# A change to a kernel

A Trainium2 kernel in raw Bass. Each change is traced through the code before it is run; then its result is given, and at the end why.

## The inputs

From the reference program:

~~~python
kernel_name = 'mk_gnn_resnorm_d2_gnn_r8_799a5f'
~~~

The reference program's inputs, by name, type and shape:

~~~text
x: float32 [6250, 48]
src: int32 [200000]
dst: int32 [200000]
edge_attr_40: float32 [200000, 40]
edge_weight: float32 [200000]
node_type_119: int32 [6250]
node_vec: float32 [6250]
L0_gnn_Wq: float32 [4, 48, 48]
L0_gnn_gq: float32 [4, 48]
L0_gnn_bq: float32 [4, 48]
L0_gnn_Wk: float32 [4, 48, 48]
L0_gnn_gk: float32 [4, 48]
L0_gnn_bk: float32 [4, 48]
L0_gnn_Wm: float32 [4, 48, 48]
L0_gnn_Wu: float32 [4, 96, 48]
L0_gnn_go: float32 [4, 48]
L0_gnn_bo: float32 [4, 48]
L0_gnn_F1W: float32 [40, 48]
L0_gnn_F1b: float32 [48]
L0_gnn_F2W: float32 [48, 48]
L0_gnn_F2b: float32 [48]
L0_gnn_gn: float32 [48]
L0_gnn_bn: float32 [48]
L0_gnn_emb: float32 [119, 32]
L0_gnn_adapt: float32 [32, 32]
~~~

## The kernel

This version passes the check below. Parts that the changes do not touch are left out, as marked.

~~~python
from contextlib import ExitStack
import concourse.bass as bass
from concourse import mybir
F32 = mybir.dt.float32
I32 = mybir.dt.int32
BF16 = mybir.dt.bfloat16
ALU = mybir.AluOpType
ACT = mybir.ActivationFunctionType
AX = mybir.AxisListType.X
P = 128
N = 6250
E = 200000
H = 48
RBF = 40
L = 4
GF = 32
NELEM = 119
NB = (N + P) // P
NN = NB * P
T = 1568
S = P * T
TC = 28
PAIRS = T // TC // 2
ROW = 44
C_CW, C_DST, C_SRC = 40, 41, 42
ST = 50
# ... lines 27 to 32 stand in the diff
CUT = 6.0
PI = 3.14159265358979
class Chain:
    def __init__(self, eng, sem, base=0):
        self.eng, self.sem, self.base, self.k = eng, sem, base, 0
    def link(self, ins):
        self.k += 1
        ins.then_inc(self.sem, 1)
        self.eng.wait_ge(self.sem, self.base + self.k)
    def end(self, ins):
        self.k += 1
        ins.then_inc(self.sem, 1)
    def last(self, per):
        assert self.k == per, (self.k, per)
def flat(ap):
    return ap.rearrange("p a b -> p (a b)")
def build(nc, a):
    root = ExitStack()
    with root:
        def sb(name, shape, dt=F32, ctx=root):
            return ctx.enter_context(nc.sbuf_tensor(name, shape, dt))
        def sem(name, ctx=root):
            return ctx.enter_context(nc.semaphore(name))
        def cleared(sems):
            with nc.Block() as block:
                @block.gpsimd
                def _(pool):
                    for s in sems:
                        nc.gpsimd.sem_clear(s)
        def two(name, ctx=root):
            return [sem(f"{name}{h}", ctx) for h in range(2)]
        bank = [root.enter_context(nc.psum_tensor(f"bank{i}", [P, 512], F32)) for i in range(8)]
        edges = nc.dram_tensor("edges_by_src", (S, ROW), F32, kind="Internal").ap()
        bydst = nc.dram_tensor("edges_by_dst", (S, 2), I32, kind="Internal").ap()
        fill = nc.dram_tensor("fill_rows", (S + NN, H), F32, kind="Internal").ap()
        state = nc.dram_tensor("state_rows", (S + P + 1, ST), F32, kind="Internal").ap()
        nodes = nc.dram_tensor("node_rows", (NN, 2 * H), F32, kind="Internal").ap()
        elems = nc.dram_tensor("element_rows", (NELEM, 2 * GF), F32, kind="Internal").ap()
        iota_f = sb("iota_f", [P, P])
        pidx = sb("pidx", [P, 1])
        ident = sb("ident", [P, P])
        ident_b = sb("ident_b", [P, P], BF16)
        before = sb("before", [P, P])
        after = sb("after", [P, P])
        ones = sb("ones", [P, P])
        iota_b = sb("iota_b", [P, P], BF16)
        count = [sb(f"count{k}", [P, NB]) for k in range(2)]
        first_i = sb("first_i", [P, NB], I32)
        last_i = [sb(f"last_i{k}", [P, NB], I32) for k in range(2)]
        zero_dma = sem("zero_dma")
        const_ready = sem("const_ready")
        const_chain = sem("const_chain")
        iota_done = sem("iota_done")
        with ExitStack() as ctx:
            iota_i = sb("iota_i", [P, P], I32, ctx)
            pidx_i = sb("pidx_i", [P, 1], I32, ctx)
            zeros = sb("zeros", [P, TC * H], F32, ctx)
            block = ctx.enter_context(nc.Block())
            @block.gpsimd
            def _(pool):
                nc.gpsimd.iota(iota_i[:, :], [[1, P]], base=0, channel_multiplier=0).then_inc(iota_done, 1)
                nc.gpsimd.iota(pidx_i[:, :], [[0, 1]], base=0, channel_multiplier=1).then_inc(iota_done, 1)
            @block.vector
            def _(dve):
                c = Chain(dve, const_chain)
                nc.vector.memset(zeros[:, :], 0.0).then_inc(const_ready, 1)
                dve.wait_ge(iota_done, 2)
                c.link(nc.vector.tensor_copy(iota_f[:, :], iota_i[:, :]))
                c.link(nc.vector.tensor_copy(pidx[:, :], pidx_i[:, :]))
                c.link(nc.vector.tensor_copy(iota_b[:, :], iota_f[:, :]))
                c.link(nc.vector.memset(ones[:, :], 1.0))
                for out, op in ((ident, ALU.is_equal), (ident_b, ALU.is_equal), (before, ALU.is_lt),
                                (after, ALU.is_gt)):
                    c.link(nc.vector.tensor_scalar(out[:, :], iota_f[:, :], pidx[:, 0:1], None, op))
            @block.sync
            def _(sp):
                sp.wait_ge(const_ready, 1)
                fill_v = fill[0:S, :].rearrange("(p t) f -> p (t f)", p=P)
                with sp.Fori(0, T // TC) as i:
                    sp.dma_start(fill_v[:, bass.ds(i * (TC * H), TC * H)], zeros[:, :]).then_inc(zero_dma, 16)
                sp.dma_start(state[S:S + P, :], zeros[:, 0:ST]).then_inc(zero_dma, 16)
                sp.dma_start(state[ZROW:ZROW + 1, :], zeros[0:1, 0:ST]).then_inc(zero_dma, 16)
                sp.wait_ge(zero_dma, 16 * (T // TC + 2))
        def sort(key):
            tag = "sd"[key]
            keys_in = a["dst_cols" if key else "src_cols"]
            other_in = a["src_cols" if key else "dst_cols"]
            with ExitStack() as sems_ctx, ExitStack() as clear_ctx, ExitStack() as ctx:
                def s_(name, shape, dt=F32):
                    return sb(f"{name}_{tag}", shape, dt, ctx)
                used = []
# ... lines 124 to 131 stand in the diff
                part_i = s_("part_i", [P, T], I32)
                lo_b = s_("lo_b", [P, T + RT], BF16)
                hi_b = s_("hi_b", [P, T + RT], BF16)
                w_all = s_("w_all", [P, T])
                w_tmp = s_("w_tmp", [P, T])
                half_pi = s_("half_pi", [P, 1])
                lo1 = [s_(f"lo1_{h}", [P, RT, P], BF16) for h in range(2)]
                hi1 = [s_(f"hi1_{h}", [P, RT, NB], BF16) for h in range(2)]
                lo1T = [s_(f"lo1T_{h}", [P, RT * P]) for h in range(2)]
                keyrow = [s_(f"keyrow_{h}", [P, RT * P], I32) for h in range(2)]
                seen = s_("seen", [P, RT + 1, NB])
                prod = s_("prod", [P, RT, NB])
# ... lines 144 to 382 stand in the diff
        sort(1)
        passes(nc, a, root, sb, sem, two, bank, (edges, bydst, fill, state, nodes, elems),
               (iota_f, pidx, ident, ones, count, first_i, last_i))
NGRP = (NB + 3) // 4
GATE_BANK = 10
def pass_sems(two, sem):
    names = ("row_landed", "fill_landed", "so_stored", "rows_used", "g_used", "qi_ready",
             "prod_done", "s_ready", "coef_ready", "v_done", "so_ready", "flags_ready", "cf_ready")
    d = {n: two(n) for n in names}
    for kind in ("init", "layer", "nbr"):
        d["g_landed", kind] = two(f"g_landed_{kind}")
        d["chain", kind] = sem(f"pass_chain_{kind}")
    return d
def passes(nc, a, root, sb, sem, two, bank, tabs, cst):
    edges, bydst, fill, state, nodes, elems = tabs
    iota_f, pidx, ident, ones, count, first_i, last_i = cst
    qnodes = nc.dram_tensor("source_rows", (NN, H), F32, kind="Internal").ap()
    NCH = T // TC
    srcf = sb("srcf", [P, T])
    same = sb("same", [P, T])
    logm = sb("logm", [P, T])
    hc = sb("hc", [P, NB, HC])
    g_all = sb("g_all", [P, 2, TC, 2 * H])
    pf_all = sb("pf_all", [P, 4, TC * H])
    x2 = g_all[:, :, :, :].rearrange("p a t f -> p (a t f)")
    sq_all = pf_all[:, :, :].rearrange("p a f -> p (a f)")
    ns = sb("ns", [P, NB, ST])
    ea = [sb(f"ea{h}", [P, TC, ROW]) for h in range(2)]
    pair_i = [sb(f"pair_i{h}", [P, TC, 2], I32) for h in range(2)]
# ... lines 412 to 459 left out
    PS = pass_sems(two, sem)
    xv96 = x2[:, 0:NB * 2 * H].rearrange("p (n f) -> p n f", f=2 * H)
    xv48 = x2[:, 0:NB * H].rearrange("p (n f) -> p n f", f=H)
    sem_rows = sem("setup_dma")
    setup_chain = sem("setup_chain")
    emb_ps = sem("emb_ps")
    emb_sb = sem("emb_sb")
    ee_dma = sem("ee_dma")
    ee_rows = sem("ee_rows")
    go, pe_go = sem("pool_go"), sem("pe_go")
    def root_site(name):
        return sem(f"var_{name}"), sem(f"std_{name}")
# ... lines 472 to 495 left out
    with ExitStack() as ctx:
# ... lines 497 to 503 left out
        block = ctx.enter_context(nc.Block())
# ... lines 505 to 522 left out
        def _(pe):
            pe.wait_ge(sem_rows, 160)
            nc.tensor.transpose(bank[0][0:GF, 0:NELEM], emb[0:NELEM, :], ident[0:NELEM, 0:NELEM]).then_inc(emb_ps, 1)
            pe.wait_ge(emb_sb, 1)
            nc.tensor.matmul(bank[1][0:NELEM, 0:GF], embT[:, 0:NELEM], adapt[:, :], start=True, stop=True
                             ).then_inc(emb_ps, 1)
        @block.gpsimd
        def _(pool):
            pool.wait_ge(ee_dma, 16)
            for j in range(NB):
                nc.gpsimd.indirect_dma_start(out=eg[:, j, :], out_offset=None, in_=elems,
                                             in_offset=bass.IndirectOffsetOnAxis(ap=typ[:, j:j + 1], axis=0)
                                             ).then_inc(ee_rows, 16)
        @block.vector
        def _(dve):
            c = Chain(dve, setup_chain)
            for h in range(2):
                for name in ("rows_used", "g_used", "qi_ready", "prod_done", "so_ready"):
                    nc.vector.sem_inc(PS[name][h], 1)
# ... lines 542 to 563 left out
    def publish(tag, run, src_rows, parts, sems):
# ... lines 565 to 568 left out
        with ExitStack() as ctx:
            block = ctx.enter_context(nc.Block())
            @block.sync
            def _(sp):
                for cols, values in parts:
                    sp.dma_start(node_v[:, :, cols], values).then_inc(table, 16)
                sp.dma_start(q_v, src_rows).then_inc(table, 16)
                sp.wait_ge(began, 16 * run + 16)
                sp.wait_ge(scattered, 16 * NB * run + 16 * NB)
                sp.dma_start(fill[0:S, :].rearrange("(p t) f -> p t f", p=P)[:, 0, :], q0[:, :]).then_inc(begun, 16)
                sp.wait_ge(begun, 16 * run + 16)
                nc.sync.sem_inc(go, 1)
            @block.gpsimd
            def _(pool):
                for j in range(NB):
                    nc.gpsimd.indirect_dma_start(
                        out=fill, out_offset=bass.IndirectOffsetOnAxis(ap=first_i[:, j:j + 1], axis=0),
                        in_=src_rows[:, j, :], in_offset=None).then_inc(scattered, 16)
                pool.wait_ge(table, 16 * n_dma * run + 16 * n_dma)
                nc.gpsimd.sem_inc(go, 1)
                nc.gpsimd.indirect_dma_start(
                    out=q0[:, :], out_offset=None, in_=qnodes,
                    in_offset=bass.IndirectOffsetOnAxis(ap=first_key[:, 0:1], axis=0)).then_inc(began, 16)
# ... lines 592 to 594 left out
    def edge_pass(kind, run):
        m = PS
        done = {"init": 0, "layer": run + 1, "nbr": L + 1}[kind]
# ... lines 598 to 829 left out
            def _(sp):
                sp.wait_ge(wanted, 1)
                sp.dma_start(prevf[1:P, :], lastf[0:P - 1, :]).then_inc(shifted, 16)
                sp.wait_ge(shifted, 16)
            @block.tensor
            def _(pe):
                pe.wait_ge(wanted, 2)
                nc.tensor.matmul(bank[0][0:H + 1, 0:P], ones[:, 0:H + 1], diag[:, :], start=True, stop=True
                                 ).then_inc(turned, 1)
# ... lines 839 to 865 left out
                def _(act):
                    act.wait_ge(chain, 2)
                    nc.scalar.activation(logm[:, :], logm[:, :], ACT.Ln)
    def finish(tag, run, key, sems):
        chain, parts, ps_ok, ex, fixed, sent, got = sems
        per = 12
# ... lines 872 to 890 left out
            def _(sp):
                sp.wait_ge(got, 16 * NB * run + 16 * NB)
                nc.sync.sem_inc(go, 1)
# ... lines 894 to 905 left out
            def _(act):
                act.wait_ge(parts, 4 * run + 2)
                nc.scalar.activation(arg[:, :], arg[:, :], ACT.Exp).then_inc(ex, 1)
                act.wait_ge(chain, per * run + 9)
                nc.scalar.activation(fa[:, :], fa[:, :], ACT.Exp).then_inc(ex, 1)
# ... lines 911 to 947 left out
        block = ctx.enter_context(nc.Block())
        @block.scalar
        def _(act):
            take_root(act, upd_root, 0, NB)
# ... lines 952 to 1015 left out
            def _(pe):
                pe.wait_ge(w_dma, 80 * l + 80)
                nc.tensor.sem_inc(pe_go, 1)
                nc.tensor.matmul(bank[4][OFF:OFF + H, 0:H], wmT[:, :], wub[:, :], start=True, stop=True
                                 ).then_inc(w_ok, 1)
                node_product(pe, None, None, l, H, wqk[:, :], 2 * H, xv96, qk_sems)
            @block.scalar
            def _(act):
                act.wait_ge(w_ok, l + 1)
                nc.scalar.copy(wu[OFF:OFF + H, :], bank[4][OFF:OFF + H, 0:H]).then_inc(w_sb, 1)
                node_product(None, act, None, l, H, None, 2 * H, xv96, qk_sems)
                take_root(act, qk_root, l, 2 * NB)
# ... lines 1028 to 1051 left out
            def _(pe):
                pe.wait_ge(lay_chain, 14 * l + 3)
                nc.tensor.sem_inc(pe_go, 1)
                node_product(pe, None, None, l, HC, wu[:, :], H, xv48, up_sems)
            @block.scalar
            def _(act):
                node_product(None, act, None, l, HC, None, H, xv48, up_sems)
                take_root(act, lay_root, l, NB)
# ... lines 1060 to 1077 left out
        block = ctx.enter_context(nc.Block())
        @block.sync
        def _(sp):
            sp.dma_start(xv48, a["x_nodes"]).then_inc(x_dma, 16)
            sp.wait_ge(mid_chain, 10)
            sp.dma_start(qnodes.rearrange("(n p) f -> p n f", p=P), xd).then_inc(r_dma, 16)
            sp.wait_ge(r_dma, 16)
        @block.scalar
        def _(act):
            take_root(act, mid_root, 0, NB)
            take_root(act, deg_root, 0, NB)
# ... lines 1089 to 1107 left out
        block = ctx.enter_context(nc.Block())
        @block.scalar
        def _(act):
            take_root(act, end_root, 0, NB)
        @block.vector
        def _(dve):
            c = Chain(dve, end_chain)
            c.link(nc.vector.tensor_tensor(xv48, ns[:, :, 0:H], xd, ALU.add))
            c.link(nc.vector.tensor_tensor(xv48, xv48, dis[:, :].unsqueeze(2).broadcast_to([P, NB, H]), ALU.mult))
            c.link(nc.vector.tensor_tensor(xv48, xv48, x1, ALU.add))
            layer_norm(c, end_root, 0, xv48, NB, sq_view(NB))
# ... lines 1119 to 1165 left out
~~~

## The check

Each version is built for the chip and then run in the instruction-level simulator with its race detector on. The run must end, and the outputs must be finite and agree with the reference within bounds. A version can fail by a data race, a semaphore race, a deadlock, NaN or inf, wrong values, a read of memory that it has not written, or a refusal by the build. The simulator fills memory that was never written with NaN and refuses most reads of bytes that still belong to an earlier tile. The race detector takes semaphore waits and drains, with what follows from them, as order. Queue order serves between TensorE's matmuls and transposes, except in the row-tile case below; on another engine it does not order a compute instruction's write after an earlier compute instruction's read, whatever the distance. It also counts as data races, when nothing orders them, two engines on one PSUM bank and 32-partition quadrant, reads included; two matmuls from different row tiles of one tiling mode into one bank and quadrant; and two Pool instructions in which different Q7 cores both read or both write the same 16 partitions, the cores being counted from each operand's start partition. A wait on an engine's compute instruction covers its earlier compute instructions. Most reads of SBUF or PSUM bytes last written under another tensor's name are refused, padding included.

## Change 1, to the kernel above

~~~diff
--- before.py
+++ after.py
@@ -27,6 +27,8 @@
 ZROW = S + P
 RT = 8
 RPAIRS = T // RT // 2
+RQ = 4
+RLOOPS = T // RT // RQ
 HC = 112
 OFF = 64
 BIG = 1e30
@@ -124,8 +126,8 @@
                 def m_(name):
                     used.append(sem(f"{name}_{tag}", sems_ctx))
                     return used[-1]
-                def mm_(name):
-                    return [m_(f"{name}{h}") for h in range(2)]
+                def mm_(name, k=2):
+                    return [m_(f"{name}{h}") for h in range(k)]
                 key_i = s_("key_i", [P, T], I32)
                 oth_i = s_("oth_i", [P, T], I32)
                 key_f = s_("key_f", [P, T])
@@ -144,239 +146,294 @@
                 junk = s_("junk", [P, P])
                 within = s_("within", [P, RT])
                 base = s_("base", [P, RT])
-                pos = [s_(f"pos_{h}", [P, RT], I32) for h in range(2)]
-                rows = [s_(f"rows_{h}", [P, RT, ROW if key == 0 else 2], F32 if key == 0 else I32)
-                        for h in range(2)]
+                pos = [s_(f"pos_{q}", [P, RT], I32) for q in range(RQ)]
+                rows = [s_(f"rows_{q}", [P, RT, ROW if key == 0 else 2], F32 if key == 0 else I32)
+                        for q in range(RQ)]
                 tot = s_("tot", [P, NB])
                 incl = s_("incl", [P, NB])
                 tmp = s_("tmp", [P, NB])
                 mask = s_("mask", [P, NB])
+                if key == 1:
+                    pairs = s_("pairs", [P, T, 2], I32)
+                    falls = s_("falls", [P, 1])
+                    unsorted_i = s_("unsorted_i", [P, 1], I32)
                 clear_ctx.callback(cleared, used)
                 loaded, prep, chain = m_("loaded"), m_("prep"), m_("chain")
                 hist_in, hist_out = mm_("hist_in"), m_("hist_out")
                 hot, hist, prefix = mm_("hot"), mm_("tile_counts"), m_("prefix")
                 seen_ok, got = mm_("seen_ok"), mm_("got")
                 turned, turned_sb = mm_("turned"), mm_("turned_sb")
-                row_dma, key_dma = mm_("row_dma"), mm_("key_dma")
-                sent = two(f"sent_{tag}")
-                keys_used, pos_ok, payload, rows_free = mm_("keys_used"), mm_("pos_ok"), mm_("payload"), mm_("rows_free")
-                go = m_("go")
+                row_dma, key_dma = mm_("row_dma", RQ), mm_("key_dma")
+                sent = [sem(f"sent_{tag}{q}") for q in range(RQ)]
+                keys_used, pos_ok = mm_("keys_used"), mm_("pos_ok", RQ)
+                payload, rows_free = mm_("payload", RQ), mm_("rows_free", RQ)
+                go, rank_chain = m_("go"), m_("rank_chain")
                 sine, wchain = m_("sine"), m_("wchain")
-                block = ctx.enter_context(nc.Block())
+                next_in, paired, falls_in = m_("next_in"), m_("paired"), m_("falls_in")
                 tile_counts = [bank[0], bank[1]]
                 got_ps = [bank[2], bank[3]]
                 turn_ps = [bank[4], bank[5]]
                 hist_ps = bank[6]
                 tot_ps = bank[7]
                 ea_v = a["edge_attr"].rearrange("(p t) f -> p t f", p=P)
-                @block.sync
-                def _(sp):
-                    sp.dma_start(key_i[:, :], keys_in[:, :]).then_inc(loaded, 16)
-                    sp.dma_start(oth_i[:, :], other_in[:, :]).then_inc(loaded, 16)
-                    sp.dma_start(w_tmp[:, :], a["edge_weight"][:, :]).then_inc(loaded, 16)
-                    krow = a["dst_rows" if key else "src_rows"]
-                    def load(i, h):
-                        sp.dma_start(keyrow[h][:, :],
-                                     krow[:, bass.ds((2 * i + h) * (RT * P), RT * P)].broadcast_to([P, RT * P])
-                                     ).then_inc(key_dma[h], 16)
+                def one_hot(h, c0):
+                    nc.vector.tensor_tensor(
+                        lo1[h][:, :, :], iota_b[:, :].unsqueeze(1).broadcast_to([P, RT, P]),
+                        lo_b[:, bass.ds(c0, RT)].unsqueeze(2).broadcast_to([P, RT, P]), ALU.is_equal)
+                    nc.vector.tensor_tensor(
+                        hi1[h][:, :, :], iota_b[:, 0:NB].unsqueeze(1).broadcast_to([P, RT, NB]),
+                        hi_b[:, bass.ds(c0, RT)].unsqueeze(2).broadcast_to([P, RT, NB]), ALU.is_equal
+                    ).then_inc(hist_in[h], 1)
+                with nc.Block() as block:
+                    @block.sync
+                    def _(sp):
+                        sp.dma_start(key_i[:, :], keys_in[:, :]).then_inc(loaded, 16)
+                        sp.dma_start(oth_i[:, :], other_in[:, :]).then_inc(loaded, 16)
+                        sp.dma_start(w_tmp[:, :], a["edge_weight"][:, :]).then_inc(loaded, 16)
+                        if key == 1:
+                            line = keys_in.rearrange("p t -> (p t)")
+                            last_row = (P - 1) * T
+                            sp.wait_ge(prep, 1)
+                            sp.dma_start(part_i[0:P - 1, :],
+                                         line[1:1 + last_row].rearrange("(p t) -> p t", t=T)).then_inc(next_in, 16)
+                            sp.dma_start(part_i[P - 1:P, 0:T - 1],
+                                         line[1 + last_row:S].rearrange("(p t) -> p t", p=1)).then_inc(next_in, 16)
+                            sp.wait_ge(paired, 1)
+                            sp.dma_start(bydst.rearrange("(p t) f -> p t f", p=P), pairs[:, :, :]
+                                         ).then_inc(next_in, 16)
+                            sp.wait_ge(next_in, 48)
+                    @block.scalar
+                    def _(act):
                         if key == 0:
-                            sp.dma_start(rows[h][:, :, 0:RBF], ea_v[:, bass.ds((2 * i + h) * RT, RT), :]
-                                         ).then_inc(row_dma[h], 16)
-                    for h in range(2):
-                        nc.sync.sem_inc(rows_free[h], 1)
-                        load(0, h)
-                    with sp.Fori(1, RPAIRS) as i:
+                            act.wait_ge(wchain, 9)
+                            nc.scalar.activation(w_all[:, :], w_all[:, :], ACT.Sin, bias=half_pi[:, 0:1],
+                                                 scale=-PI / CUT).then_inc(sine, 1)
+                        else:
+                            act.wait_ge(loaded, 48)
+                            nc.scalar.copy(pairs[:, :, 0], oth_i[:, :])
+                            nc.scalar.copy(pairs[:, :, 1], key_i[:, :]).then_inc(paired, 1)
+                    @block.tensor
+                    def _(pe):
+                        pe.wait_ge(prep, 1)
+                        nc.tensor.matmul(hist_ps[:, 0:NB], lo1[0][:, 0, :], hi1[0][:, 0, :], start=True, stop=False,
+                                         skip_group_check=True).then_inc(hist_out, 1)
+                        with pe.Fori(0, RPAIRS) as i:
+                            for h in range(2):
+                                pe.wait_ge(hist_in[h], i + 1)
+                                for j in range(RT):
+                                    ins = nc.tensor.matmul(hist_ps[:, 0:NB], lo1[h][:, j, :], hi1[h][:, j, :],
+                                                           start=False, stop=False, skip_group_check=True)
+                                ins.then_inc(hot[h], 1)
+                        pe.wait_ge(prep, 2)
+                        nc.tensor.matmul(hist_ps[:, 0:NB], lo1[0][:, 0, :], hi1[0][:, 0, :], start=False, stop=True,
+                                         skip_group_check=True).then_inc(hist_out, 1)
+                        pe.wait_ge(prep, 3)
+                        nc.tensor.matmul(tot_ps[:, 0:NB], ones[:, :], count[key][:, :], start=True, stop=True)
+                        nc.tensor.matmul(tot_ps[:, 64:64 + NB], after[:, :], count[key][:, :], start=True,
+                                         stop=True).then_inc(prefix, 1)
+                        if key == 1:
+                            pe.wait_ge(falls_in, 1)
+                            nc.tensor.matmul(tile_counts[0][:, 0:1], ones[:, :], falls[:, :], start=True, stop=True
+                                             ).then_inc(falls_in, 1)
+                    @block.vector
+                    def _(dve):
+                        c = Chain(dve, chain)
+                        w = Chain(dve, wchain)
+                        c.link(nc.vector.memset(half_pi[:, :], PI / 2))
+                        c.link(nc.vector.memset(lo_b[:, T:T + RT], 0.0))
+                        c.link(nc.vector.memset(hi_b[:, T:T + RT], 0.0))
+                        c.link(nc.vector.memset(lo1[0][:, 0, :], 0.0))
+                        if key == 1:
+                            c.link(nc.vector.memset(part_i[:, :], NN))
+                        nc.vector.memset(hi1[0][:, 0, :], 0.0).then_inc(prep, 1)
+                        dve.wait_ge(prep, 1)
+                        dve.wait_ge(loaded, 48)
+                        if key == 0:
+                            w.link(nc.vector.tensor_single_scalar(w_all[:, :], w_tmp[:, :], 0.5 / CUT, ALU.mult))
+                            w.link(nc.vector.tensor_copy(part_i[:, :], w_all[:, :]))
+                            w.link(nc.vector.tensor_copy(w_all[:, :], part_i[:, :]))
+                            w.link(nc.vector.scalar_tensor_tensor(w_all[:, :], w_all[:, :], -2 * CUT, w_tmp[:, :],
+                                                                  ALU.mult, ALU.add))
+                            w.link(nc.vector.scalar_tensor_tensor(w_all[:, :], w_all[:, :], -1.0, w_all[:, :],
+                                                                  ALU.mult, ALU.max))
+                            w.link(nc.vector.tensor_scalar(key_f[:, :], w_all[:, :], -1.0, 2 * CUT, ALU.mult, ALU.add))
+                            w.link(nc.vector.tensor_tensor(w_all[:, :], w_all[:, :], key_f[:, :], ALU.min))
+                            w.link(nc.vector.tensor_scalar(w_tmp[:, :], w_tmp[:, :], CUT, None, ALU.is_lt))
+                            w.link(nc.vector.tensor_scalar(w_all[:, :], w_all[:, :], 0.0, None, ALU.max))
+                        else:
+                            dve.wait_ge(next_in, 32)
+                            c.link(nc.vector.tensor_tensor(w_all[:, :], part_i[:, :], key_i[:, :], ALU.is_lt))
+                            nc.vector.tensor_reduce(falls[:, :], w_all[:, :], AX, ALU.add).then_inc(falls_in, 1)
+                            dve.wait_ge(falls_in, 2)
+                            c.link(nc.vector.tensor_copy(unsorted_i[:, :], tile_counts[0][:, 0:1]))
+                        c.link(nc.vector.tensor_copy(key_f[:, :], key_i[:, :]))
+                        c.link(nc.vector.tensor_single_scalar(part_i[:, :], key_i[:, :], P - 1, ALU.bitwise_and))
+                        c.link(nc.vector.tensor_copy(lo_b[:, 0:T], part_i[:, :]))
+                        c.link(nc.vector.tensor_single_scalar(part_i[:, :], key_i[:, :], 7, ALU.logical_shift_right))
+                        c.link(nc.vector.tensor_copy(hi_b[:, 0:T], part_i[:, :]))
+                        dve.wait_ge(hist_out, 1)
                         for h in range(2):
-                            sp.wait_ge(sent[h], 16 * RT * i)
-                            nc.sync.sem_inc(rows_free[h], 1)
-                            sp.wait_ge(keys_used[h], i)
-                            load(i, h)
-                    for h in range(2):
-                        sp.wait_ge(sent[h], 16 * RT * RPAIRS)
-                @block.scalar
-                def _(act):
-                    if key == 0:
-                        act.wait_ge(wchain, 9)
-                        nc.scalar.activation(w_all[:, :], w_all[:, :], ACT.Sin, bias=half_pi[:, 0:1],
-                                             scale=-PI / CUT).then_inc(sine, 1)
-                        act.wait_ge(wchain, 11)
-                    with act.Fori(0, RPAIRS) as i:
+                            nc.vector.sem_inc(hot[h], 1)
+                        with dve.Fori(0, RPAIRS) as i:
+                            for h in range(2):
+                                dve.wait_ge(hot[h], i + 1)
+                                one_hot(h, (2 * i + h) * RT)
+                        if key == 0:
+                            dve.wait_ge(sine, 1)
+                            w.link(nc.vector.tensor_scalar(w_all[:, :], w_all[:, :], 0.5, 0.5, ALU.mult, ALU.add))
+                            w.link(nc.vector.tensor_tensor(w_all[:, :], w_all[:, :], w_tmp[:, :], ALU.mult))
                         for h in range(2):
-                            c0 = (2 * i + h) * RT
-                            act.wait_ge(turned[h], i + 1)
-                            act.wait_ge(pos_ok[h], i + 1)
-                            nc.scalar.copy(lo1T[h][:, :], bank_bf(turn_ps[h])).then_inc(turned_sb[h], 1)
-                            act.wait_ge(rows_free[h], i + 1)
+                            dve.wait_ge(hot[h], RPAIRS + 1)
+                        c.link(nc.vector.memset(lo1[0][:, 0, :], 0.0))
+                        nc.vector.memset(hi1[0][:, 0, :], 0.0).then_inc(prep, 1)
+                        dve.wait_ge(hist_out, 2)
+                        nc.vector.tensor_copy(count[key][:, :], hist_ps[:, 0:NB]).then_inc(prep, 1)
+                        dve.wait_ge(prep, 3)
+                        dve.wait_ge(prefix, 1)
+                        c.link(nc.vector.tensor_copy(tot[:, :], tot_ps[:, 0:NB]))
+                        c.link(nc.vector.tensor_tensor_scan(incl[:, :], ones[:, 0:NB], tot[:, :], 0.0,
+                                                            ALU.mult, ALU.add))
+                        c.link(nc.vector.tensor_tensor(incl[:, :], incl[:, :], tot[:, :], ALU.subtract))
+                        c.link(nc.vector.tensor_tensor(seen[:, RT, :], incl[:, :], tot_ps[:, 64:64 + NB], ALU.add))
+                        c.link(nc.vector.tensor_single_scalar(mask[:, :], count[key][:, :], 0.0, ALU.is_gt))
+                        c.link(nc.vector.tensor_tensor(tmp[:, :], seen[:, RT, :], count[key][:, :], ALU.add))
+                        c.link(nc.vector.tensor_single_scalar(tmp[:, :], tmp[:, :], -1.0 - ZROW, ALU.add))
+                        c.link(nc.vector.tensor_tensor(tmp[:, :], tmp[:, :], mask[:, :], ALU.mult))
+                        c.link(nc.vector.tensor_single_scalar(tmp[:, :], tmp[:, :], float(ZROW), ALU.add))
+                        c.link(nc.vector.tensor_copy(last_i[key][:, :], tmp[:, :]))
+                        if key == 0:
+                            c.link(nc.vector.tensor_scalar(incl[:, :], iota_f[:, 0:NB], float(P), pidx[:, 0:1],
+                                                           ALU.mult, ALU.add))
+                            c.link(nc.vector.tensor_single_scalar(incl[:, :], incl[:, :], float(S), ALU.add))
+                            c.link(nc.vector.tensor_tensor(tmp[:, :], seen[:, RT, :], incl[:, :], ALU.subtract))
+                            c.link(nc.vector.tensor_tensor(tmp[:, :], tmp[:, :], mask[:, :], ALU.mult))
+                            c.link(nc.vector.tensor_tensor(tmp[:, :], tmp[:, :], incl[:, :], ALU.add))
+                            c.link(nc.vector.tensor_copy(first_i[:, :], tmp[:, :]))
+                def rank():
+                    with nc.Block() as block:
+                        rank_block(block)
+                def rank_block(block):
+                    @block.sync
+                    def _(sp):
+                        krow = a["dst_rows" if key else "src_rows"]
+                        def load(i, q):
+                            k = RQ * i + q
+                            sp.dma_start(keyrow[q % 2][:, :],
+                                         krow[:, bass.ds(k * (RT * P), RT * P)].broadcast_to([P, RT * P])
+                                         ).then_inc(key_dma[q % 2], 16)
                             if key == 0:
-                                act.wait_ge(row_dma[h], 16 * i + 16)
-                                nc.scalar.copy(rows[h][:, :, C_CW], w_all[:, bass.ds(c0, RT)])
-                                nc.scalar.copy(rows[h][:, :, C_DST].bitcast(I32), oth_i[:, bass.ds(c0, RT)])
-                                nc.scalar.copy(rows[h][:, :, C_SRC + 1], key_f[:, bass.ds(c0, RT)])
-                                nc.scalar.copy(rows[h][:, :, C_SRC].bitcast(I32),
-                                               key_i[:, bass.ds(c0, RT)]).then_inc(payload[h], 1)
-                            else:
-                                nc.scalar.copy(rows[h][:, :, 0], oth_i[:, bass.ds(c0, RT)])
-                                nc.scalar.copy(rows[h][:, :, 1], key_i[:, bass.ds(c0, RT)]).then_inc(payload[h], 1)
-                @block.gpsimd
-                def _(pool):
-                    out = edges if key == 0 else bydst
-                    with pool.Fori(0, RPAIRS) as i:
-                        for h in range(2):
-                            pool.wait_ge(pos_ok[h], i + 2)
-                            pool.wait_ge(payload[h], i + 1)
-                            nc.gpsimd.sem_inc(go, 1)
-                            for j in range(RT):
-                                nc.gpsimd.indirect_dma_start(
-                                    out=out[:, :], out_offset=bass.IndirectOffsetOnAxis(ap=pos[h][:, j:j + 1], axis=0),
-                                    in_=rows[h][:, j, :], in_offset=None).then_inc(sent[h], 16)
-                @block.tensor
-                def _(pe):
-                    pe.wait_ge(prep, 1)
-                    nc.tensor.matmul(hist_ps[:, 0:NB], lo1[0][:, 0, :], hi1[0][:, 0, :], start=True, stop=False,
-                                     skip_group_check=True).then_inc(hist_out, 1)
-                    with pe.Fori(0, RPAIRS) as i:
-                        for h in range(2):
-                            pe.wait_ge(hist_in[h], i + 1)
-                            for j in range(RT):
-                                ins = nc.tensor.matmul(hist_ps[:, 0:NB], lo1[h][:, j, :], hi1[h][:, j, :],
-                                                       start=False, stop=False, skip_group_check=True)
-                            ins.then_inc(hot[h], 1)
-                    pe.wait_ge(prep, 2)
-                    nc.tensor.matmul(hist_ps[:, 0:NB], lo1[0][:, 0, :], hi1[0][:, 0, :], start=False, stop=True,
-                                     skip_group_check=True).then_inc(hist_out, 1)
-                    pe.wait_ge(prep, 3)
-                    nc.tensor.matmul(tot_ps[:, 0:NB], ones[:, :], count[key][:, :], start=True, stop=True)
-                    nc.tensor.matmul(tot_ps[:, 64:64 + NB], after[:, :], count[key][:, :], start=True,
-                                     stop=True).then_inc(prefix, 1)
-                    with pe.Fori(0, RPAIRS) as i:
-                        for h in range(2):
-                            pe.wait_ge(hist_in[h], RPAIRS + i + 1)
-                            for j in range(RT):
-                                nc.tensor.transpose(bank_bf(turn_ps[h])[:, j * P:(j + 1) * P], lo1[h][:, j, :],
-                                                    ident_b[:, :])
-                            nc.tensor.matmul(tile_counts[h][:, 0:NB], lo1[h][:, 0, :], hi1[h][:, 0, :],
-                                             start=True, stop=True).then_inc(turned[h], 1)
-                            for j in range(1, RT):
-                                ins = nc.tensor.matmul(tile_counts[h][:, j * NB:(j + 1) * NB], lo1[h][:, j, :],
-                                                       hi1[h][:, j, :], start=True, stop=True)
-                            ins.then_inc(hist[h], 1)
-                            pe.wait_ge(turned_sb[h], i + 1)
-                            pe.wait_ge(seen_ok[h], i + 1)
-                            for j in range(RT):
-                                ins = nc.tensor.matmul(got_ps[h][:, j * NB:(j + 1) * NB],
-                                                       lo1T[h][:, j * P:(j + 1) * P], seen[:, j, :],
-                                                       start=True, stop=True)
-                            ins.then_inc(got[h], 1)
-                @block.vector
-                def _(dve):
-                    c = Chain(dve, chain)
-                    w = Chain(dve, wchain)
-                    for h in range(2):
-                        nc.vector.sem_inc(pos_ok[h], 1)
-                    c.link(nc.vector.memset(half_pi[:, :], PI / 2))
-                    c.link(nc.vector.memset(lo_b[:, T:T + RT], 0.0))
-                    c.link(nc.vector.memset(hi_b[:, T:T + RT], 0.0))
-                    c.link(nc.vector.memset(lo1[0][:, 0, :], 0.0))
-                    nc.vector.memset(hi1[0][:, 0, :], 0.0).then_inc(prep, 1)
-                    dve.wait_ge(prep, 1)
-                    dve.wait_ge(loaded, 48)
-                    if key == 0:
-                        w.link(nc.vector.tensor_single_scalar(w_all[:, :], w_tmp[:, :], 0.5 / CUT, ALU.mult))
-                        w.link(nc.vector.tensor_copy(part_i[:, :], w_all[:, :]))
-                        w.link(nc.vector.tensor_copy(w_all[:, :], part_i[:, :]))
-                        w.link(nc.vector.scalar_tensor_tensor(w_all[:, :], w_all[:, :], -2 * CUT, w_tmp[:, :],
-                                                              ALU.mult, ALU.add))
-                        w.link(nc.vector.scalar_tensor_tensor(w_all[:, :], w_all[:, :], -1.0, w_all[:, :],
-                                                              ALU.mult, ALU.max))
-                        w.link(nc.vector.tensor_scalar(key_f[:, :], w_all[:, :], -1.0, 2 * CUT, ALU.mult, ALU.add))
-                        w.link(nc.vector.tensor_tensor(w_all[:, :], w_all[:, :], key_f[:, :], ALU.min))
-                        w.link(nc.vector.tensor_scalar(w_tmp[:, :], w_tmp[:, :], CUT, None, ALU.is_lt))
-                        w.link(nc.vector.tensor_scalar(w_all[:, :], w_all[:, :], 0.0, None, ALU.max))
-                        dve.wait_ge(sine, 1)
-                        w.link(nc.vector.tensor_scalar(w_all[:, :], w_all[:, :], 0.5, 0.5, ALU.mult, ALU.add))
-                        w.link(nc.vector.tensor_tensor(w_all[:, :], w_all[:, :], w_tmp[:, :], ALU.mult))
-                    c.link(nc.vector.tensor_copy(key_f[:, :], key_i[:, :]))
-                    c.link(nc.vector.tensor_single_scalar(part_i[:, :], key_i[:, :], P - 1, ALU.bitwise_and))
-                    c.link(nc.vector.tensor_copy(lo_b[:, 0:T], part_i[:, :]))
-                    c.link(nc.vector.tensor_single_scalar(part_i[:, :], key_i[:, :], 7, ALU.logical_shift_right))
-                    c.link(nc.vector.tensor_copy(hi_b[:, 0:T], part_i[:, :]))
-                    dve.wait_ge(hist_out, 1)
-                    def one_hot(h, c0):
-                        nc.vector.tensor_tensor(
-                            lo1[h][:, :, :], iota_b[:, :].unsqueeze(1).broadcast_to([P, RT, P]),
-                            lo_b[:, bass.ds(c0, RT)].unsqueeze(2).broadcast_to([P, RT, P]), ALU.is_equal)
-                        nc.vector.tensor_tensor(
-                            hi1[h][:, :, :], iota_b[:, 0:NB].unsqueeze(1).broadcast_to([P, RT, NB]),
-                            hi_b[:, bass.ds(c0, RT)].unsqueeze(2).broadcast_to([P, RT, NB]), ALU.is_equal
-                        ).then_inc(hist_in[h], 1)
-                    for h in range(2):
-                        nc.vector.sem_inc(hot[h], 1)
-                    with dve.Fori(0, RPAIRS) as i:
-                        for h in range(2):
-                            dve.wait_ge(hot[h], i + 1)
-                            one_hot(h, (2 * i + h) * RT)
-                    for h in range(2):
-                        dve.wait_ge(hot[h], RPAIRS + 1)
-                    c.link(nc.vector.memset(lo1[0][:, 0, :], 0.0))
-                    nc.vector.memset(hi1[0][:, 0, :], 0.0).then_inc(prep, 1)
-                    dve.wait_ge(hist_out, 2)
-                    nc.vector.tensor_copy(count[key][:, :], hist_ps[:, 0:NB]).then_inc(prep, 1)
-                    dve.wait_ge(prefix, 1)
-                    c.link(nc.vector.tensor_copy(tot[:, :], tot_ps[:, 0:NB]))
-                    c.link(nc.vector.tensor_tensor_scan(incl[:, :], ones[:, 0:NB], tot[:, :], 0.0, ALU.mult, ALU.add))
-                    c.link(nc.vector.tensor_tensor(incl[:, :], incl[:, :], tot[:, :], ALU.subtract))
-                    c.link(nc.vector.tensor_tensor(seen[:, RT, :], incl[:, :], tot_ps[:, 64:64 + NB], ALU.add))
-                    c.link(nc.vector.tensor_single_scalar(mask[:, :], count[key][:, :], 0.0, ALU.is_gt))
-                    c.link(nc.vector.tensor_tensor(tmp[:, :], seen[:, RT, :], count[key][:, :], ALU.add))
-                    c.link(nc.vector.tensor_single_scalar(tmp[:, :], tmp[:, :], -1.0 - ZROW, ALU.add))
-                    c.link(nc.vector.tensor_tensor(tmp[:, :], tmp[:, :], mask[:, :], ALU.mult))
-                    c.link(nc.vector.tensor_single_scalar(tmp[:, :], tmp[:, :], float(ZROW), ALU.add))
-                    c.link(nc.vector.tensor_copy(last_i[key][:, :], tmp[:, :]))
-                    if key == 0:
-                        c.link(nc.vector.tensor_scalar(incl[:, :], iota_f[:, 0:NB], float(P), pidx[:, 0:1],
-                                                       ALU.mult, ALU.add))
-                        c.link(nc.vector.tensor_single_scalar(incl[:, :], incl[:, :], float(S), ALU.add))
-                        c.link(nc.vector.tensor_tensor(tmp[:, :], seen[:, RT, :], incl[:, :], ALU.subtract))
-                        c.link(nc.vector.tensor_tensor(tmp[:, :], tmp[:, :], mask[:, :], ALU.mult))
-                        c.link(nc.vector.tensor_tensor(tmp[:, :], tmp[:, :], incl[:, :], ALU.add))
-                        c.link(nc.vector.tensor_copy(first_i[:, :], tmp[:, :]))
-                    one_hot(0, 0)
-                    done = c.k
-                    per = 2 * (1 + 2 * (RT - 1) + 3)
-                    with dve.Fori(0, RPAIRS) as i:
-                        c = Chain(dve, chain, done + per * i)
-                        for h in range(2):
-                            n = i + 1
-                            dve.wait_ge(hist[h], n)
-                            dve.wait_ge(key_dma[h], 16 * n)
-                            c.link(nc.vector.tensor_copy(seen[:, 0, :], seen[:, RT, :]))
-                            for j in range(RT):
-                                add = nc.vector.tensor_tensor(seen[:, j + 1, :], seen[:, j, :],
-                                                              tile_counts[h][:, j * NB:(j + 1) * NB], ALU.add)
-                                if j == RT - 1:
-                                    add.then_inc(seen_ok[h], 1)
+                                sp.dma_start(rows[q][:, :, 0:RBF], ea_v[:, bass.ds(k * RT, RT), :]
+                                             ).then_inc(row_dma[q], 16)
+                        for q in range(RQ):
+                            nc.sync.sem_inc(rows_free[q], 1)
+                            if q >= 2:
+                                sp.wait_ge(keys_used[q % 2], q // 2)
+                            load(0, q)
+                        with sp.Fori(1, RLOOPS) as i:
+                            for q in range(RQ):
+                                sp.wait_ge(sent[q], 16 * RT * i)
+                                nc.sync.sem_inc(rows_free[q], 1)
+                                sp.wait_ge(keys_used[q % 2], (RQ // 2) * i + q // 2)
+                                load(i, q)
+                        for q in range(RQ):
+                            sp.wait_ge(sent[q], 16 * RT * RLOOPS)
+                    @block.scalar
+                    def _(act):
+                        with act.Fori(0, RLOOPS) as i:
+                            for q in range(RQ):
+                                h, n = q % 2, (RQ // 2) * i + q // 2 + 1
+                                c0 = (RQ * i + q) * RT
+                                act.wait_ge(turned[h], n)
+                                nc.scalar.copy(lo1T[h][:, :], bank_bf(turn_ps[h])).then_inc(turned_sb[h], 1)
+                                act.wait_ge(rows_free[q], i + 1)
+                                if key == 0:
+                                    act.wait_ge(row_dma[q], 16 * i + 16)
+                                    nc.scalar.copy(rows[q][:, :, C_CW], w_all[:, bass.ds(c0, RT)])
+                                    nc.scalar.copy(rows[q][:, :, C_DST].bitcast(I32), oth_i[:, bass.ds(c0, RT)])
+                                    nc.scalar.copy(rows[q][:, :, C_SRC + 1], key_f[:, bass.ds(c0, RT)])
+                                    nc.scalar.copy(rows[q][:, :, C_SRC].bitcast(I32),
+                                                   key_i[:, bass.ds(c0, RT)]).then_inc(payload[q], 1)
                                 else:
-                                    add.then_inc(chain, 1)
-                                nc.vector.scalar_tensor_tensor(
-                                    junk[:, :], keyrow[h][:, j * P:(j + 1) * P], key_f[:, bass.ds((2 * i + h) * RT + j, 1)],
-                                    before[:, :], ALU.is_equal, ALU.mult, accum_out=within[:, j:j + 1]
-                                ).then_inc(keys_used[h] if j == RT - 1 else chain, 1)
-                                if j == RT - 1:
-                                    dve.wait_ge(seen_ok[h], n)
-                                    dve.wait_ge(keys_used[h], n)
-                                else:
-                                    c.k += 2
-                                    dve.wait_ge(chain, c.base + c.k)
-                            one_hot(1 - h, (2 * i + h + 1) * RT)
-                            dve.wait_ge(got[h], n)
-                            c.link(nc.vector.tensor_tensor(
-                                prod[:, :, :], got_ps[h][:, 0:RT * NB].rearrange("p (j n) -> p j n", j=RT),
-                                hi1[h][:, :, :], ALU.mult))
-                            c.link(nc.vector.tensor_reduce(base[:, :], prod[:, :, :], AX, ALU.add))
-                            c.link(nc.vector.tensor_tensor(base[:, :], base[:, :], within[:, :], ALU.add))
-                            dve.wait_ge(rows_free[h], i + 1)
-                            nc.vector.tensor_copy(pos[h][:, :], base[:, :]).then_inc(pos_ok[h], 1)
-                        c.last(per)
+                                    nc.scalar.copy(rows[q][:, :, 0], oth_i[:, bass.ds(c0, RT)])
+                                    nc.scalar.copy(rows[q][:, :, 1], key_i[:, bass.ds(c0, RT)]
+                                                   ).then_inc(payload[q], 1)
+                    @block.gpsimd
+                    def _(pool):
+                        out = edges if key == 0 else bydst
+                        with pool.Fori(0, RLOOPS) as i:
+                            for q in range(RQ):
+                                pool.wait_ge(pos_ok[q], i + 1)
+                                pool.wait_ge(payload[q], i + 1)
+                                nc.gpsimd.sem_inc(go, 1)
+                                for j in range(RT):
+                                    nc.gpsimd.indirect_dma_start(
+                                        out=out[:, :],
+                                        out_offset=bass.IndirectOffsetOnAxis(ap=pos[q][:, j:j + 1], axis=0),
+                                        in_=rows[q][:, j, :], in_offset=None).then_inc(sent[q], 16)
+                    @block.tensor
+                    def _(pe):
+                        with pe.Fori(0, RLOOPS) as i:
+                            for q in range(RQ):
+                                h, n = q % 2, (RQ // 2) * i + q // 2 + 1
+                                pe.wait_ge(hist_in[h], RPAIRS + n)
+                                for j in range(RT):
+                                    nc.tensor.transpose(bank_bf(turn_ps[h])[:, j * P:(j + 1) * P], lo1[h][:, j, :],
+                                                        ident_b[:, :])
+                                nc.tensor.matmul(tile_counts[h][:, 0:NB], lo1[h][:, 0, :], hi1[h][:, 0, :],
+                                                 start=True, stop=True).then_inc(turned[h], 1)
+                                for j in range(1, RT):
+                                    ins = nc.tensor.matmul(tile_counts[h][:, j * NB:(j + 1) * NB], lo1[h][:, j, :],
+                                                           hi1[h][:, j, :], start=True, stop=True)
+                                ins.then_inc(hist[h], 1)
+                                pe.wait_ge(turned_sb[h], n)
+                                pe.wait_ge(seen_ok[h], n)
+                                for j in range(RT):
+                                    ins = nc.tensor.matmul(got_ps[h][:, j * NB:(j + 1) * NB],
+                                                           lo1T[h][:, j * P:(j + 1) * P], seen[:, j, :],
+                                                           start=True, stop=True)
+                                ins.then_inc(got[h], 1)
+                    @block.vector
+                    def _(dve):
+                        one_hot(0, 0)
+                        per = RQ * (1 + 2 * (RT - 1) + 3)
+                        with dve.Fori(0, RLOOPS) as i:
+                            c = Chain(dve, rank_chain, per * i)
+                            for q in range(RQ):
+                                h, n = q % 2, (RQ // 2) * i + q // 2 + 1
+                                k = RQ * i + q
+                                dve.wait_ge(hist[h], n)
+                                dve.wait_ge(key_dma[h], 16 * n)
+                                c.link(nc.vector.tensor_copy(seen[:, 0, :], seen[:, RT, :]))
+                                for j in range(RT):
+                                    add = nc.vector.tensor_tensor(seen[:, j + 1, :], seen[:, j, :],
+                                                                  tile_counts[h][:, j * NB:(j + 1) * NB], ALU.add)
+                                    add.then_inc(seen_ok[h] if j == RT - 1 else rank_chain, 1)
+                                    nc.vector.scalar_tensor_tensor(
+                                        junk[:, :], keyrow[h][:, j * P:(j + 1) * P],
+                                        key_f[:, bass.ds(k * RT + j, 1)],
+                                        before[:, :], ALU.is_equal, ALU.mult, accum_out=within[:, j:j + 1]
+                                    ).then_inc(keys_used[h] if j == RT - 1 else rank_chain, 1)
+                                    if j == RT - 1:
+                                        dve.wait_ge(seen_ok[h], n)
+                                        dve.wait_ge(keys_used[h], n)
+                                    else:
+                                        c.k += 2
+                                        dve.wait_ge(rank_chain, c.base + c.k)
+                                one_hot(1 - h, (k + 1) * RT)
+                                dve.wait_ge(got[h], n)
+                                c.link(nc.vector.tensor_tensor(
+                                    prod[:, :, :], got_ps[h][:, 0:RT * NB].rearrange("p (j n) -> p j n", j=RT),
+                                    hi1[h][:, :, :], ALU.mult))
+                                c.link(nc.vector.tensor_reduce(base[:, :], prod[:, :, :], AX, ALU.add))
+                                c.link(nc.vector.tensor_tensor(base[:, :], base[:, :], within[:, :], ALU.add))
+                                dve.wait_ge(rows_free[q], i + 1)
+                                nc.vector.tensor_copy(pos[q][:, :], base[:, :]).then_inc(pos_ok[q], 1)
+                            c.last(per)
+                if key == 0:
+                    rank()
+                else:
+                    with nc.If(nc.values_load(unsorted_i[0:1, 0:1], min_val=0, max_val=S) > 0):
+                        rank()
         def bank_bf(b):
             return b[:, :].bitcast(BF16)
         sort(0)
~~~

### Trace

1. Hunks in order.
 - Constants: `RQ = 4`, `RLOOPS = T // RT // RQ` = 1568/8/4 = 49.
 - `mm_` takes a count.
 - `pos` and `rows` go from 2 to 4 buffers. With `key == 1`, `pairs`, `falls` and `unsorted_i` are new.
 - Semaphores: `row_dma`, `pos_ok`, `payload`, `rows_free` and `sent` become four each. `rank_chain`, `next_in`, `paired` and `falls_in` are new.
 - The single block is split into a histogram block and `rank_block`. With `key == 1` the histogram block also tests whether the keys are already sorted: it loads the next keys into `part_i`, counts falls, sums them through PE into `tile_counts[0]` (bank 0), and stores `bydst` directly.
 - `rank()` runs always for key 0, and under `nc.If(...)` for key 1.
 - The ACT wait on `pos_ok` before the `lo1T` copy is gone. The `pos_ok` presets are gone, and the pool now waits for `i + 1`.

2. Trip counts and space. 49 trips × 4 = 196 groups, equal to 2 × `RPAIRS` = 2 × 98. The last `one_hot(1 - h, (k + 1) * RT)` has k = 195 and reads columns 1568 to 1575, which are the memset padding of `lo_b` and `hi_b` (T + RT wide). `pairs` adds 12544 bytes per partition. The six [P, T] tensors take 37632, and the remaining printed sort tensors are a few tens of KiB, far below 208 KiB.

3. Is `lo1T[h]` overwritten while PE still reads it, now that ACT does not wait on `pos_ok`? ACT waits `turned[h]` ≥ n. PE increments it on a matmul issued after the `got` matmuls of n-1, which read `lo1T[h]`. A wait on an engine's compute instruction covers its earlier compute instructions, and TensorE matmuls complete in program order by the Trainium skill's TensorE page. The line `pe.wait_ge(hist_in[h], RPAIRS + n)` precedes the new transposes. This closes.

4. PSUM banks in the rank block.
 - Bank 4+h: PE rewrites it at n+1 after `turned_sb[h]` ≥ n.
 - Bank h: PE rewrites `tile_counts[h]` after the `hist_in[h]` increment. DVE gives that increment from the `one_hot` of the previous group, after the adds of the group before that.
 - Bank 2+h: PE writes after `seen_ok[h]` ≥ n, which DVE issues after the linked `prod` of n-1.
 All three are ordered.

5. Four-slot handshakes. At start SP sets `rows_free[0..3]` in turn. For q=2 it waits `keys_used[0]` ≥ 1, which DVE gives in k=0 and which needs only the key load of k=0. For q=3 it waits `keys_used[1]` ≥ 1, given in k=1. At i=1, q=0 it waits `sent[0]` ≥ 128 and `keys_used[0]` ≥ 2, and the latter covers k=2, the last reader of `keyrow[0]`. At i=24, q=2 it waits `keys_used[0]` ≥ 49, for n=49 complete, before loading n=50. At i=48, q=3 it waits `keys_used[1]` ≥ 97, and n=98 is the last load. `pos[q]` is rewritten only after `rows_free[q]` ≥ i+1, hence after the earlier scatter. The chain count per trip is 4 × (1 + 14 + 3) = 72 and matches `per`. This closes.

6. The histogram block with key 0. DVE makes 9 `w` links, and ACT takes the sine at `wchain` 9. DVE continues with `key_f`, `part_i` and the one-hots, none of which touches `w_all` or `half_pi`. It waits `sine` before reading `w_all`. `count[key]` is published by `prep` 3 and PE waits for that. Sort 0 gets through: PE's first loop wait, `hist_in[0]` ≥ 1, is met by DVE's first `one_hot`, since the falls branch is skipped.

7. The histogram block with key 1, DMA side. SP waits `prep` 1 and issues two loads into `part_i`, each adding 16 to `next_in`. It then waits `paired` and issues the `bydst` store, also on `next_in`. DVE waits `next_in` ≥ 32. Can the store's 16 help meet that wait? `paired` comes from ACT after `loaded` 48 and says nothing about the two loads. The Trainium skill's DMA page says completion is not FIFO per issuing engine, and that two DMAs in flight on one semaphore can fill each other's count. So the 32 can be met by one load plus the store: a semaphore race, and with it a possible early read of `part_i`. Whether the store overlaps the loads depends on timing. ACT must first do two copies of 1568 elements after `loaded`, while the loads can go out once `prep` is 1.

8. The histogram block with key 1, PE against DVE. DVE order: memsets, `prep` 1, `loaded` 48, `next_in` 32, the `is_lt`, then `tensor_reduce(falls...)` with `falls_in` +1 → 1, then `dve.wait_ge(falls_in, 2)`. Only after that wait come `key_f`, `lo_b`, `hi_b`, the `hot` presets and the `one_hot` loop.
 Who brings `falls_in` to 2? Only the PE matmul into `tile_counts[0][:, 0:1]`.

9. Where does that matmul stand on PE? PE order: wait `prep` 1, the zero matmul with `hist_out` 1, then `pe.Fori(0, RPAIRS)`, whose first instruction is `pe.wait_ge(hist_in[h], i + 1)`, at h=0, i=0: `hist_in[0]` ≥ 1. Next come `prep` 2, `prep` 3, the two `tot_ps` matmuls, and last `pe.wait_ge(falls_in, 1)` with the falls matmul.
 What raises `hist_in[0]` in this block? Only `one_hot`, which DVE issues after its `falls_in` ≥ 2 wait. Sort 1's `m_` makes its own semaphores under tag `d`, and the callback `cleared` zeroes the previous sort's, so nothing is left over to lift it.
 DVE stands at `falls_in` = 1 waiting for 2, and PE stands at `hist_in[0]` = 0 waiting for 1. Neither can move on any schedule, whatever the keys are.

10. Could another engine break the cycle? SP passes `next_in` 48 and ends, ACT ends after `paired`, and the pool has no body in this block. None of them increments `falls_in` or `hist_in`. The `nc.If` after the block is never reached.

11. Remaining places. `part_i[0:P-1]` takes 127 × 1568 keys from offset 1, and the last row takes 1567 keys and keeps `NN` at the end. `pairs` is written by ACT before `paired`. `unsorted_i` would be written before the block ends. These are in order.

12. Weighing. The PE/DVE cycle in sort 1 is certain on every schedule. The `next_in` sharing is a real semaphore race that a strict detector may report a little earlier, in the same block, so it is the main alternative. The expected first failure is the hang: DVE on `falls_in` ≥ 2, PE on `hist_in[0]` ≥ 1.

Verdict before the run: it deadlocks (chance of passing: 3 in 100).

### Result

The version failed with a semaphore race.

~~~text
SemaphoreRace: SP (I-1337) increments semaphore 201:next_in_d from 32 to 48 and is not ordered after DVE (I-1398)'s wait for it >= 32, which can be met by SP (I-1334) (incremented it to 16), SP (I-1335) (incremented it to 32) and also by SP (I-1335) (incremented it to 32) and this update: on hardware the wait may pass after either.
~~~

## Trying a fix

Step 7 found this race: the `bydst` store lifts `next_in_d` from 32 to 48 unordered against DVE's wait for 32. A repair must order it after both loads. Step 9's PE/DVE cycle on `falls_in` and `hist_in[0]` also needs mending, by moving the falls matmul.

~~~diff
--- before.py
+++ after.py
@@ -200,4 +200,5 @@
                                          line[1 + last_row:S].rearrange("(p t) -> p t", p=1)).then_inc(next_in, 16)
                             sp.wait_ge(paired, 1)
+                            sp.wait_ge(next_in, 32)
                             sp.dma_start(bydst.rearrange("(p t) f -> p t f", p=P), pairs[:, :, :]
                                          ).then_inc(next_in, 16)
@@ -218,4 +219,8 @@
                         nc.tensor.matmul(hist_ps[:, 0:NB], lo1[0][:, 0, :], hi1[0][:, 0, :], start=True, stop=False,
                                          skip_group_check=True).then_inc(hist_out, 1)
+                        if key == 1:
+                            pe.wait_ge(falls_in, 1)
+                            nc.tensor.matmul(tile_counts[0][:, 0:1], ones[:, :], falls[:, :], start=True, stop=True
+                                             ).then_inc(falls_in, 1)
                         with pe.Fori(0, RPAIRS) as i:
                             for h in range(2):
@@ -232,8 +237,4 @@
                         nc.tensor.matmul(tot_ps[:, 64:64 + NB], after[:, :], count[key][:, :], start=True,
                                          stop=True).then_inc(prefix, 1)
-                        if key == 1:
-                            pe.wait_ge(falls_in, 1)
-                            nc.tensor.matmul(tile_counts[0][:, 0:1], ones[:, :], falls[:, :], start=True, stop=True
-                                             ).then_inc(falls_in, 1)
                     @block.vector
                     def _(dve):
~~~

SP issues the store only after both loads have raised `next_in` to 32, so its increment follows those that DVE counts. PE now answers `falls_in` before its first `hist_in` wait, so DVE reaches the one-hots. The falls matmul uses bank 0 while the open histogram group stays in bank 6. No count or space total changes. The main risk is the conditional rank block and the code after it. Chance of passing: 73 in 100.

The patched version passed the check.

The pass confirms that the two edits together suffice. Neither edit was run alone, so no run shows the cycle of step 9 by itself, and the patched version was not run on a chip. The patch removes the race but adds more order than the data needs: the store reads only `pairs`, yet it now waits for both loads into `part_i` and gives up that overlap. A semaphore for the store alone would keep it, so a repair need not order the store after both loads, as was said before the patch.

## Why change 1 failed

For a wait for at least a count that DMAs are still to bring, an uncounted increment is safe only if it is ordered after the wait or after the increments counted. The Trainium skill's DMA page gives the reason: a later DMA's engine completions can fill an earlier one's count. Before the change, `loaded` carried three loads and each wait on it took the full 48.

A chip is exposed too once the cycle of steps 8 and 9 is mended and `next_in` stays shared: an entry not yet loaded holds the memset `NN`, which hides a fall, so unsorted keys could skip `rank()` (not run). This needs the store to overlap an unfinished load.

The trace in hindsight. Step 12 went wrong, not the search. Step 7 had the race, yet step 12 ranked the hang first because that was certain. It assumed without checking that the hang is met before the race.

The printed code showed the order. SP and ACT depend on nothing in the cycle, and step 10 itself wrote "SP passes `next_in` 48 and ends". So the store's increment takes place even if DVE and PE already stand blocked, and a hang can be declared only once everything has stopped. Step 7's "depends on timing" applies to stale data; the missing order is the same on every schedule, so the race was certain as well.

The cycle of steps 8 and 9 follows from the code, but no run shows it. The patched version does not have it, because the `falls` matmul now stands ahead of PE's histogram loop.

To carry over. When a DMA is added to a semaphore on which another engine waits for a partial total, check that its increment is ordered after that wait or after the increments that the wait counts. Where a hang is also found, check whether the racing increment lies outside the blocked cycle and waits for nothing in it, since it then happens before the stall is complete.
